# A change to a kernel

A Trainium2 kernel in raw Bass. Each change is traced through the code before it is run; then its result is given, and at the end why.

## The inputs

From the reference program:

~~~python
kernel_name = 'mk_decoder_postln_d1_seqx_r4_3c7790'
~~~

The reference program's inputs, by name, type and shape:

~~~text
x: float32 [4, 1024, 256]
ctx_768: float32 [4, 77, 192]
mask_BxS_bk0: bool [4, 1024]
L0_attn_Wqkv: float32 [768, 256]
L0_attn_Wout: float32 [256, 256]
L0_attn_Wpos: float32 [16, 4]
L0_attn_coeffs: float32 [4, 101]
L0_xattn_Wq: float32 [256, 256]
L0_xattn_Wkv: float32 [512, 192]
L0_ffn_Wg: float32 [8, 256]
L0_ffn_W1: float32 [8, 512, 256]
L0_ffn_b1: float32 [8, 512]
L0_ffn_A1: float32 [8, 16, 256]
L0_ffn_B1: float32 [8, 512, 16]
L0_ffn_W2: float32 [8, 256, 512]
L0_ffn_b2: float32 [8, 256]
L0_ffn_A2: float32 [8, 16, 512]
L0_ffn_B2: float32 [8, 256, 16]
L0_ffn_W3: float32 [8, 512, 256]
L0_ffn_b3: float32 [8, 512]
L0_ffn_A3: float32 [8, 16, 256]
L0_ffn_B3: float32 [8, 512, 16]
~~~

## The kernel

This version passes the check below. Parts that the changes do not touch are left out, as marked.

~~~python
import math
from contextlib import ExitStack
import numpy as np
import concourse.bass as bass
from concourse import mybir
F32 = mybir.dt.float32
BF16 = mybir.dt.bfloat16
I32 = mybir.dt.int32
U8 = mybir.dt.uint8
ALU = mybir.AluOpType
ACT = mybir.ActivationFunctionType
AXX = mybir.AxisListType.X
RMAX = bass.bass_isa.ReduceOp.max
P = 128
B, S, D = 4, 1024, 256
# ... lines 16 to 23 left out
CH = 512
NCH = T // CH
JT = S // P
# ... lines 27 to 35 left out
TT = CH // P
NTT = T // P
# ... lines 38 to 44 left out
def load_slots(eng, stack, rows, parts, hg, b, done):
    for slot, part in enumerate(parts):
        eng.dma_start(rows[slot * HD:(slot + 1) * HD, :, :], part_rows(stack, hg, b, part * HD, HD)).then_inc(done, 16)
# ... lines 48 to 53 left out
def load_heads(eng, io, sa, m):
    hg, b, i = m // B, m % B, m % 2
    q, k, v, loaded = sa["q"][i], sa["k"][i], sa["v"][i], sa["loaded"][i]
    load_slots(eng, io["qstack"], q, Q_PARTS, hg, b, loaded)
    eng.dma_start(q[ROWS:ROWS + 1, :, :], part_rows(io["qstack"], hg, b, NORM_ROW, 1)).then_inc(loaded, 16)
    load_slots(eng, io["kstack"], k, K_PARTS, hg, b, loaded)
    rows = io["vpad"].rearrange("(b j p) (g c) -> b g p j c", j=JT, p=P, c=P)
    eng.dma_start(v[:, :, :], rows[b, hg]).then_inc(loaded, 16)
HEAD_LOADS = 16 * (2 * SLOTS + 2)
def attention_space(nc, ctx):
    def sb(name, shape, dt=F32):
        return ctx.enter_context(nc.sbuf_tensor("sa_" + name, shape, dt))
    def sem(name):
        return ctx.enter_context(nc.semaphore("sa_" + name))
    return {
# ... lines 69 to 73 left out
        "loaded": [sem(f"loaded{i}") for i in range(2)],
# ... lines 75 to 83 left out
def front(nc, io, cc, cs, sa):
    with ExitStack() as ctx:
        def sb(name, shape, dt=F32):
            return ctx.enter_context(nc.sbuf_tensor("qp_" + name, shape, dt))
        def sem(name):
            return ctx.enter_context(nc.semaphore("qp_" + name))
# ... lines 90 to 127 left out
        block = ctx.enter_context(nc.Block())
# ... lines 129 to 135 left out
        def _(sp):
# ... lines 137 to 143 left out
            def store(c):
                for u in range(4):
                    dst = (io["kstack"] if u < 2 else io["qstack"])[u % 2]
# ... lines 147 to 154 left out
                for n in range(2):
                    sp.wait_ge(v_copied, 2 * c + n + 1)
                    rows = io["vpad"][bass.ds(c * CH + n * 2 * P, 2 * P), :]
# ... lines 158 to 183 left out
        def _(pe):
# ... lines 185 to 262 left out
                nc.tensor.matmul(ps_u[0][0:1, 0:8], k_top[0:8, 0:1], cc["ident"][0:8, 0:8], start=True, stop=True
                                 ).then_inc(kmax_mm, 1)
# ... lines 265 to 293 left out
        def _(act):
            for dst, name in ((coeffs, "coeffs"), (wpos, "wposT"), (ramp, "ramp")):
                act.dma_start(dst[:, :], io[name]).then_inc(small_loaded, 16)
            act.dma_start(onehot[:, :], io["onehot"]).then_inc(onehot_loaded, 16)
            def finish(c, u):
                act.wait_ge(rest_done, 4 * c + u + 1)
                nc.scalar.activation(parts[u][:, 1, :], rest[u][:, :], ACT.Copy).then_inc(mid_done, 1)
                if u >= 2:
                    act.wait_ge(norm_ready, 4 * c + u + 1)
                    nc.scalar.activation(norms[u - 2][:, :], ps_n[u % 2][0:8, :], ACT.Sqrt).then_inc(root_done, 1)
            for c in range(NCH):
                for u in range(4):
                    act.wait_ge(qk_ready, 4 * c + u + 1)
                    if c >= 1:
                        act.wait_ge(unit_stored[u], per_unit[u] * c)
                    nc.scalar.activation(parts[u][:, 0, :], ps_u[u][:, :], ACT.Copy).then_inc(hi_done, 1)
                    nc.scalar.activation(squares[u][:, :], ps_u[u][:, :], ACT.Square).then_inc(sq_done, 1)
                    if u >= 1:
                        finish(c, u - 1)
                finish(c, 3)
                if c == 1:
                    act.wait_ge(spare_drained, use["line3"] + 1)
                    nc.scalar.activation(factor, line[:, :], ACT.Exp, scale=0.25).then_inc(factor_done, 1)
            act.wait_ge(kmax_mm, 2)
            nc.scalar.activation(k_top[:, 2:3], ps_u[1][:, 0:1], ACT.Sqrt).then_inc(kmax_done, 1)
        @block.vector
        def _(dve):
# ... lines 321 to 423 left out
        def _(pool):
            for c in range(NCH):
                for u in range(4):
                    pool.wait_ge(mid_done, 4 * c + u + 1)
                    nc.gpsimd.tensor_tensor(parts[u][:, 2, :], rest[u][:, :], parts[u][:, 1, :],
                                            ALU.subtract).then_inc(lo_done, 1)
                if c == NCH - 2:
                    pool.wait_ge(spare_drained, use["shift"] + 1)
                    nc.gpsimd.tensor_tensor(cs["top"][:, 3:4], cs["top"][:, 2:3], cs["half"][:, :], ALU.pow
                                            ).then_inc(set_up, 1)
# ... lines 434 to 441 left out
def self_attention(nc, io, cc, sa):
    with ExitStack() as ctx:
        def sb(name, shape, dt=F32):
            return ctx.enter_context(nc.sbuf_tensor("sa_" + name, shape, dt))
        def sem(name):
            return ctx.enter_context(nc.semaphore("sa_" + name))
        RING, LAG = 4, 3
        q, k, v, loaded = sa["q"], sa["k"], sa["v"], sa["loaded"]
# ... lines 450 to 457 left out
        sum_scores, factor_scores, added, exp_done, factor_exp, weighted, pv_done = (
            sem(n) for n in ("sum_scores", "factor_scores", "added", "exp_done", "factor_exp", "weighted", "pv_done"))
        o_copied = sem("o_copied")
        o_stored = [sem(f"o_stored{i}") for i in range(2)]
        block = ctx.enter_context(nc.Block())
        @block.sync
        def _(sp):
            def load(m):
                sp.wait_ge(pv_done, STEPS * (m - 1))
                load_heads(sp, io, sa, m)
# ... lines 468 to 495 left out
        def _(pe):
            def scores(s):
                m, ih, jt = s // STEPS, (s // JT) % IH, s % JT
                if s % STEPS == 0:
                    pe.wait_ge(loaded[m % 2], HEAD_LOADS * (m // 2 + 1))
                for half in range(2):
# ... lines 502 to 505 left out
                    else:
                        n = sums_before(s, half)
                        into, ready = ps_sum[n % 2], sum_scores
                        if n >= 2:
                            pe.wait_ge(added, n - 1)
# ... lines 511 to 515 left out
            def values(s):
# ... lines 517 to 520 left out
                if is_factor(s, 1):
                    pe.wait_ge(weighted, factors_before(s) + 1)
# ... lines 523 to 532 left out
        def _(dve):
# ... lines 534 to 538 left out
            for s in range(NSTEP):
# ... lines 540 to 543 left out
                if s >= RING:
                    dve.wait_ge(pv_done, s - RING + 1)
                for half in range(2):
                    if not is_factor(s, half):
                        dve.wait_ge(sum_scores, sums_before(s, half) + 1)
                        nc.vector.tensor_tensor(probs[s % RING][:, 2 * half:2 * half + 2, :],
                                                ps_sum[sums_before(s, half) % 2][:, :, :],
                                                strips[hg % 2][:, 2 * half:2 * half + 2, c1 - CH:c1][:, :, ::-1],
                                                ALU.add).then_inc(added, 1)
# ... lines 553 to 560 left out
        def _(act):
            def exp_of_scores(s):
                act.wait_ge(factor_scores, factors_before(s) + 1)
                if s >= RING:
                    act.wait_ge(pv_done, s - RING + 1)
                nc.scalar.activation(probs[s % RING][:, 2:4, :], ps_factor[:, :, :], ACT.Exp,
                                     scale=0.25).then_inc(factor_exp, 1)
            def exp_of_sums(s):
                heads = 2 if is_factor(s, 1) else HPG
                act.wait_ge(added, sums_before(s, 0) + heads // 2)
                nc.scalar.activation(probs[s % RING][:, 0:heads, :], probs[s % RING][:, 0:heads, :], ACT.Exp,
                                     scale=0.25).then_inc(exp_done, 1)
            for s in range(NSTEP + 1):
                if s < NSTEP and is_factor(s, 1):
                    exp_of_scores(s)
                if s >= 1:
                    exp_of_sums(s - 1)
        @block.gpsimd
        def _(pool):
            for s in range(NSTEP):
                hg, ih, jt = s // (B * STEPS), (s // JT) % IH, s % JT
                c1 = STRIP - (ih * CH + (JT - 1 - jt) * P)
                if s % (B * STEPS) == 0:
                    pool.wait_ge(factors_loaded[hg % 2], 16 * (hg // 2 + 1))
                if is_factor(s, 1):
                    pool.wait_ge(factor_exp, factors_before(s) + 1)
                    nc.gpsimd.tensor_tensor(probs[s % RING][:, 2:4, :], probs[s % RING][:, 2:4, :],
                                            factors[hg % 2][:, :, c1 - CH:c1][:, :, ::-1], ALU.mult).then_inc(weighted, 1)
# ... lines 589 to 600 left out
def cross_constants(nc, ctx):
    arena = ctx.enter_context(nc.sbuf_tensor("arena", [P, ARENA], F32))
    space = CrossSpace(arena)
    cc = {
# ... lines 605 to 610 left out
        "flag": ctx.enter_context(nc.sbuf_tensor("flag", [P, 1], I32)),
        "w_loaded": ctx.enter_context(nc.semaphore("cross_w_loaded")),
        "den_loaded": ctx.enter_context(nc.semaphore("den_loaded")),
        "rec_done": ctx.enter_context(nc.semaphore("rec_done")),
        "rec_stored": ctx.enter_context(nc.semaphore("rec_stored")),
        "oc0_loaded": ctx.enter_context(nc.semaphore("oc0_loaded")),
        "x10_loaded": ctx.enter_context(nc.semaphore("x10_loaded")),
    }
    return cc
def cross_setup_space(nc, ctx):
    def sb(name, shape, dt=F32):
        return ctx.enter_context(nc.sbuf_tensor("cs_" + name, shape, dt))
# ... lines 623 to 631 left out
def load_cross_constants(act, io, cc, cs):
    for dst, name in ((cs["ctx_a"], "ctxT_a"), (cs["ctx_b"], "ctxT_b"), (cs["wkv_a"], "wkvT_a"),
# ... lines 634 to 636 left out
        act.dma_start(dst[:, :], io[name]).then_inc(cc["w_loaded"], 16)
    for dst, name in ((cc["wout"], "woutT"), (cc["wq"], "wqT"), (cc["wg"], "wgT")):
        act.dma_start(dst[:, :, :], io[name].rearrange("(k p) e -> p k e", p=P)).then_inc(cc["w_loaded"], 16)
# ... lines 640 to 652 left out
def moments_of(dve, nc, stats_done, stats_count, stats, moments, halves_done, before, done):
    gap = moments[:, :, 2]
    spread = moments[:, :, 3]
    dve.wait_ge(stats_done, stats_count)
    nc.vector.tensor_tensor(gap, stats[:, :, 1], stats[:, :, 4], ALU.subtract).then_inc(halves_done, 1)
    nc.vector.tensor_tensor(moments[:, :, 0:2], stats[:, :, 1:3], stats[:, :, 4:6], ALU.add).then_inc(halves_done, 1)
# ... lines 659 to 663 left out
    nc.vector.scalar_tensor_tensor(out=moments[:, :, 1], in0=moments[:, :, 1], scalar=1.0 / D, in1=spread,
                                   op0=ALU.mult, op1=ALU.add).then_inc(done, 1)
# ... lines 666 to 672 left out
        after, before = n >= 1, n + 1 < NCH
# ... lines 674 to 680 left out
def cross_block(nc, io, cc, x2_all, logits):
    with ExitStack() as ctx:
        def sb(name, shape, dt=F32):
            return ctx.enter_context(nc.sbuf_tensor("cb_" + name, shape, dt))
        def sem(name):
            return ctx.enter_context(nc.semaphore("cb_" + name))
        wout, wq, wg, ident, ones, mask = (cc[n] for n in ("wout", "wq", "wg", "ident", "ones", "mask"))
# ... lines 688 to 699 left out
        stats = [sb(f"stats{i}", [P, TT, 6]) for i in range(2)]
# ... lines 701 to 720 left out
        dve_done, var_done, rstd_done, rstd_masked_done = (
            sem(n) for n in ("dve_done", "var_done", "rstd_done", "rstd_masked_done"))
        var2_done, rstd2_done, normed2, verdict = (
            sem(n) for n in ("var2_done", "rstd2_done", "normed2", "verdict"))
        block = ctx.enter_context(nc.Block())
# ... lines 726 to 739 left out
        def _(sp):
            sp.dma_start(den[:, B - 1, :], den_rows(io, B - 1)).then_inc(cc["den_loaded"], 16)
            load_outputs(sp, io, oc[1], recb[1], 1, o_loaded[1])
            load_residual(sp, io, x1[1], 1, x_loaded[1])
            sp.wait_ge(cc["rec_done"], B)
            sp.dma_start(rec_rows(io, B - 1), rec[:, B - 1, :]).then_inc(cc["rec_stored"], 16)
            for n in range(2, NCH):
                wait_filled(sp, "project", n - 2, 1)
                if n == 2 * (B - 1):
                    sp.wait_ge(cc["rec_stored"], 16 * B)
                load_outputs(sp, io, oc[n % 2], recb[n % 2], n, o_loaded[n % 2])
                sp.wait_ge(kept, TT * (n - 1))
                sp.wait_ge(masked, TT * (n - 1))
                load_residual(sp, io, x1[n % 2], n, x_loaded[n % 2])
        @block.tensor
        def _(pe):
# ... lines 756 to 783 left out
            def logits_of(n, j):
# ... lines 785 to 790 left out
                for h in range(2):
                    rows = slice(32 * (2 * i + h), 32 * (2 * i + h) + 32)
# ... lines 793 to 874 left out
        def _(act):
# ... lines 876 to 893 left out
            def copy_outputs(n, g):
                use = OH + g
                act.wait_ge(att_filled, ATT * n + use + 1)
                nc.scalar.activation(oT[:, g, :], ps_att[use % 2][:, :], ACT.Copy).then_inc(att_drained[use % 2], 1)
# ... lines 898 to 922 left out
        def _(dve):
            done = [0]
            def counted_step(instruction):
                done[0] += 1
                instruction.then_inc(dve_done, 1)
                return done[0]
            nc.vector.memset(exponent[:, :], -0.5)
            nc.vector.memset(eps[:, :], EPS).then_inc(set_up, 1)
            def moments_of_tiles(last, stats, moments, done_at):
                gap, spread = moments[:, :, 2], moments[:, :, 3]
                dve.wait_ge(dve_done, last)
                gap_at = counted_step(nc.vector.tensor_tensor(gap, stats[:, :, 1], stats[:, :, 4], ALU.subtract))
                counted_step(nc.vector.tensor_tensor(moments[:, :, 0:2], stats[:, :, 1:3], stats[:, :, 4:6], ALU.add))
                dve.wait_ge(dve_done, gap_at)
                spread_at = counted_step(nc.vector.scalar_tensor_tensor(out=spread, in0=gap, scalar=0.25, in1=gap,
                                                                        op0=ALU.mult, op1=ALU.mult))
                dve.wait_ge(dve_done, spread_at)
                nc.vector.tensor_scalar(moments[:, :, 0], moments[:, :, 0], 0.5, None, ALU.mult)
                nc.vector.scalar_tensor_tensor(out=moments[:, :, 1], in0=moments[:, :, 1], scalar=1.0 / D, in1=spread,
                                               op0=ALU.mult, op1=ALU.add).then_inc(done_at, 1)
# ... lines 943 to 965 left out
            def divide(n):
                for s in range(TT):
# ... lines 968 to 971 left out
                    dve.wait_ge(dve_done, last)
# ... lines 973 to 981 left out
            def statistics2(n, summed):
                dve.wait_ge(dve_done, summed)
# ... lines 984 to 1004 left out
            for n in range(NCH):
                if n >= 1:
                    divide(n - 1)
                    summed = add_x1(n - 1)
# ... lines 1009 to 1026 left out
            summed = add_x1(NCH - 1)
# ... lines 1028 to 1031 left out
            dve.wait_ge(dve_done, last)
# ... lines 1033 to 1037 left out
            dve.wait_ge(dve_done, last)
            counted_step(nc.vector.tensor_scalar(cc["flag"][:, :], few[:, :], P - 0.5, None, ALU.is_lt))
        @block.gpsimd
        def _(pool):
# ... lines 1042 to 1045 left out
            def root1(n):
                pool.wait_ge(var_done, n + 1)
                nc.gpsimd.tensor_tensor(rstd[0][:, :], moments[0][:, :, 1], eps[:, :], ALU.add).then_inc(rstd_done, 1)
                pool.wait_ge(rstd_done, 2 * n + 1)
                nc.gpsimd.tensor_tensor(rstd[0][:, :], rstd[0][:, :], exponent[:, :], ALU.pow).then_inc(rstd_done, 1)
                pool.wait_ge(rstd_done, 2 * n + 2)
# ... lines 1052 to 1057 left out
            def root2(n):
                pool.wait_ge(var2_done, n + 1)
                nc.gpsimd.tensor_tensor(rstd[1][:, :], moments[1][:, :, 1], eps[:, :], ALU.add).then_inc(rstd2_done, 1)
# ... lines 1061 to 1076 left out
def exact_attention(nc, io, cc, x2_all, logits):
    with ExitStack() as ctx:
        def sb(name, shape, dt=F32):
            return ctx.enter_context(nc.sbuf_tensor("ex_" + name, shape, dt))
        def sem(name):
            return ctx.enter_context(nc.semaphore("ex_" + name))
        flag = cc["flag"]
        wout, wq, wg, mask, k_pad, v_all = (cc[n] for n in ("wout", "wq", "wg", "mask", "k_pad", "v_all"))
        ident = cc["ident"]
# ... lines 1086 to 1117 left out
        stats = sb("stats", [P, TT, 6])
# ... lines 1119 to 1140 left out
        block = ctx.enter_context(nc.Block())
        @block.sync
        def _(sp):
            needed = sp.value_load(flag[0:1, 0:1], min_val=0, max_val=1)
            with sp.If(needed > 0):
                sp.sem_inc(pv_done, 1)
                with sp.Fori(0, HG) as hg:
                    sp.wait_ge(pv_done, 1 + hg * (B * STEPS))
                    load_strips(sp, io, strips, hg).then_inc(strips_loaded, 16)
                    with sp.Fori(0, B) as b:
# ... lines 1151 to 1154 left out
                        sp.dma_start(v[:, :, :], io["vpad"].rearrange("(b j p) (g c) -> b g p j c", j=JT, p=P, c=P)[b, hg]
                                     ).then_inc(loaded, 16)
# ... lines 1157 to 1174 left out
        def _(pe):
            needed = pe.value_load(flag[0:1, 0:1], min_val=0, max_val=1)
            with pe.If(needed > 0):
# ... lines 1178 to 1180 left out
                with pe.Fori(0, HG * B) as g:
                    pe.wait_ge(loaded, 16 * (2 * SLOTS + 1) * g + 16 * (2 * SLOTS + 1))
                    for n in range(NM):
                        h, it = n // JT, n % JT
                        pe.wait_ge(maxed, 1 + NM * g + n)
                        if n == 0:
                            pe.wait_ge(added, 1 + 2 * STEPS * g)
# ... lines 1188 to 1192 left out
                    nc.tensor.transpose(ps_t[:, :], peaks[:, :], ident[:, :]).then_inc(turned, 1)
# ... lines 1194 to 1272 left out
        def _(dve):
            needed = dve.value_load(flag[0:1, 0:1], min_val=0, max_val=1)
            with dve.If(needed > 0):
                nc.vector.memset(k[ROWS:ROWS + SPLIT, :, :], 1.0).then_inc(ones_set, 1)
                with dve.Fori(0, HG) as hg:
                    with dve.Fori(0, B) as b:
                        g = hg * B + b
                        dve.wait_ge(strips_loaded, 16 * hg + 16)
                        for n in range(NM):
# ... lines 1282 to 1284 left out
                            nc.vector.tensor_tensor(work[:, 0:2, :].rearrange("p a c -> p (a c)"),
                                                    ps_s[0][:, :, :].rearrange("p a c -> p (a c)"),
                                                    strips[:, h, STRIP - c0 - S:STRIP - c0][:, ::-1], ALU.add).then_inc(logits_added, 1)
# ... lines 1288 to 1304 left out
                        for t in range(STEPS):
                            ih, jt = t // JT, t % JT
                            c0 = ih * CH + (JT - 1 - jt) * P
                            for half in range(2):
                                dve.wait_ge(scores_ready, 2 * (STEPS * g + t) + half + 1)
                                nc.vector.tensor_tensor(work[:, 2 * half:2 * half + 2, :], ps_s[half][:, :, :],
                                                        strips[:, 2 * half:2 * half + 2,
                                                               STRIP - c0 - CH:STRIP - c0][:, :, ::-1],
                                                        ALU.add).then_inc(added, 1)
# ... lines 1314 to 1317 left out
                with dve.Fori(0, B) as b:
                    for c in range(2):
# ... lines 1320 to 1325 left out
                        def normalise(src, dst, moment):
# ... lines 1327 to 1336 left out
                            nc.vector.tensor_scalar(moments[:, :, 1], moments[:, :, 1], EPS, None,
                                                    ALU.add).then_inc(dve_phase, 1)
# ... lines 1339 to 1353 left out
                        step(nc.vector.tensor_tensor(x1[:, :, :].rearrange("p t d -> p (t d)"),
                                                     ps_s[0][:, :, :].rearrange("p a c -> p (a c)"),
                                                     x1[:, :, :].rearrange("p t d -> p (t d)"), ALU.add))
                        normalise(x1, lambda t: x2_all[:, bass.ds(TT * n + t, 1), :].rearrange("p a d -> p (a d)"), 0)
                        nc.vector.tensor_tensor(x1m[:, :, :], x2_all[:, bass.ds(TT * n, TT), :],
# ... lines 1359 to 1377 left out
                        step(nc.vector.tensor_tensor(x1[:, :, :], x1[:, :, :], x2_all[:, bass.ds(TT * n, TT), :],
                                                     ALU.add))
                        normalise(x1, lambda t: x1m[:, t, :], 1)
                        step(nc.vector.tensor_tensor(x2_all[:, bass.ds(TT * n, TT), :], x1m[:, :, :], x1m[:, :, :], ALU.max))
# ... lines 1382 to 1389 left out
        @block.scalar
        def _(act):
            needed = act.value_load(flag[0:1, 0:1], min_val=0, max_val=1)
            with act.If(needed > 0):
                act.sem_inc(o_stored, 1)
                with act.Fori(0, HG * B) as g:
                    for t in range(STEPS):
                        act.wait_ge(added, 1 + 2 * (STEPS * g + t) + 2)
                        nc.scalar.activation(work[:, :, :], work[:, :, :], ACT.Exp, scale=0.25).then_inc(exp_done, 1)
                        if t % JT == JT - 1:
# ... lines 1400 to 1402 left out
                            nc.scalar.activation(o_out[:, :], ps_o[n][:, :], ACT.Copy).then_inc(o_copied, 1)
                with act.Fori(0, NCH) as n:
# ... lines 1405 to 1407 left out
                    nc.scalar.activation(xT[:, 0, :], ps_o[0][:, :], ACT.Copy)
                    nc.scalar.activation(xT[:, 1, :], ps_o[1][:, :], ACT.Copy).then_inc(act_phase, 1)
                    act.wait_ge(pe_phase, PE_PHASES * n + Q_READY)
                    nc.scalar.activation(qT[:, :, :], ps_s[1][:, :, :], ACT.Copy, scale=HD ** -0.5).then_inc(act_phase, 1)
                    for t in range(TT):
# ... lines 1413 to 1415 left out
                        for m in range(4):
                            last = nc.scalar.activation(pT[:, 4 * m:4 * m + 4, t * P:(t + 1) * P],
                                                        ps_s[m // 2][:NK, m % 2, :].rearrange("p (h t) -> p h t", h=4),
                                                        ACT.Copy)
                        last.then_inc(act_phase, 1)
                    act.wait_ge(pe_phase, PE_PHASES * n + O_READY)
                    for m in range(2):
                        last = nc.scalar.activation(oT[:, 2 * m:2 * m + 2, :], ps_s[m][:, :, :], ACT.Copy)
# ... lines 1424 to 1427 left out
                    nc.scalar.activation(x2T[:, 0, :], ps_o[0][:, :], ACT.Copy)
                    nc.scalar.activation(x2T[:, 1, :], ps_o[1][:, :], ACT.Copy).then_inc(act_phase, 1)
# ... lines 1430 to 1432 left out
def route_and_merge(nc, io, arena, x2_all, logits, weights, token_of, place_of, tile_expert, w1, w3, w2, b13,
                    ident):
    with ExitStack() as ctx:
        def sb(name, shape, dt=F32):
            return ctx.enter_context(nc.sbuf_tensor("ro_" + name, shape, dt))
        def sem(name):
            return ctx.enter_context(nc.semaphore("ro_" + name))
# ... lines 1440 to 1454 left out
        first, second, equal, key, rest, total, run, run2 = (
            space.take(P, NTT, E_) for _ in range(8))
# ... lines 1457 to 1462 left out
        ps_c = [ctx.enter_context(nc.psum_tensor(f"ro_c{i}", [P, NTT, E_], F32)) for i in range(2)]
        ps_m = [ctx.enter_context(nc.psum_tensor(f"ro_m{i}", [P, HID], F32)) for i in range(6)]
# ... lines 1465 to 1470 left out
        block = ctx.enter_context(nc.Block())
        @block.sync
        def _(sp):
            for dst, name in ((tri, "tri"), (ones, "all_ones"), (order, "order"), (slots, "slots"),
                              (lanes, "lanes"), (numbers, "numbers"), (dump, "dump")):
                sp.dma_start(dst[:, :], io[name]).then_inc(const_loaded, 16)
            for i in range(2):
                sp.wait_ge(cleared, i + 1)
                sp.dma_start(factors[i][0:R, :], io["factors"][i]).then_inc(factors_loaded[i], 16)
            sp.dma_start(io["x2_rows"].rearrange("(t p) d -> p t d", p=P), x2_all[:, :, :]).then_inc(x2_stored, 16)
            for dst, name in ((w1, "w1T"), (w3, "w3T"), (w2, "w2T")):
                sp.dma_start(dst[:, :, :, :], io[name].rearrange("e (k p) n -> p e k n", p=P)).then_inc(w_loaded, 16)
            sp.dma_start(b13[:, :, :, :].rearrange("p e a h -> p (e a h)"),
                         bass.AP(io["b13"].tensor, 0, [[0, P], [1, E_ * 2 * HID]])).then_inc(bias_loaded, 16)
            sp.dma_start(ident[:, :], io["ident"]).then_inc(bias_loaded, 16)
            with sp.Fori(0, E_ // 2 - 1) as pair:
                for i in range(2):
                    sp.wait_ge(low_rank, 6 * (2 * pair + i) + 6)
                    sp.dma_start(factors[i][0:R, :], io["factors"][2 * pair + i + 2]).then_inc(factors_loaded[i], 16)
            sp.wait_ge(bias_loaded, 32)
            sp.wait_ge(x2_stored, 16)
        @block.tensor
        def _(pe):
# ... lines 1494 to 1522 left out
        @block.scalar
        def _(act):
            act.wait_ge(difference, 1)
            nc.scalar.activation(e2[:, :], top2[:, :], ACT.Exp).then_inc(exp_done, 1)
        @block.vector
        def _(dve):
# ... lines 1529 to 1545 left out
            step(nc.vector.scalar_tensor_tensor(out=rest[:, :, :], in0=first[:, :, :], scalar=-3e38,
                                                in1=logits[:, :, :], op0=ALU.mult, op1=ALU.add))
            pick(rest[:, :, :], top2[:, :], second[:, :, :])
            nc.vector.tensor_tensor(equal[:, :, :], first[:, :, :], second[:, :, :], ALU.add).then_inc(chosen, 1)
            nc.vector.tensor_tensor(top2[:, :], top2[:, :], top1[:, :], ALU.subtract).then_inc(difference, 1)
            dve.wait_ge(exp_done, 1)
            step(nc.vector.tensor_scalar(best[:, :], e2[:, :], 1.0, None, ALU.add))
            step(nc.vector.reciprocal(weights[:, 0, :], best[:, :]))
            step(nc.vector.tensor_tensor(weights[:, 1, :], e2[:, :], weights[:, 0, :], ALU.mult))
            dve.wait_ge(counted, 1)
            step(nc.vector.tensor_copy(total[:, :, :], ps_c[1][:, :, :]))
            src, dst = total, run
            for shift in (1, 2, 4, 8, 16):
                nc.vector.tensor_copy(dst[:, 0:shift, :], src[:, 0:shift, :])
                step(nc.vector.tensor_tensor(dst[:, shift:, :], src[:, shift:, :], src[:, :NTT - shift, :], ALU.add))
                src, dst = dst, (run2 if dst is run else run)
            step(nc.vector.tensor_scalar(count_i[:, 0, :], src[:, NTT - 1, :], float(P - 1), None, ALU.add))
# ... lines 1563 to 1565 left out
            for shift in (1, 2, 4):
                nc.vector.tensor_copy(b[:, 0:shift], a[:, 0:shift])
                step(nc.vector.tensor_tensor(b[:, shift:], a[:, shift:], a[:, :E_ - shift], ALU.add))
# ... lines 1569 to 1573 left out
            step(nc.vector.tensor_tensor(key[:, :, :], ps_c[0][:, :, :], key[:, :, :], ALU.add))
            step(nc.vector.tensor_tensor(key[:, :, :], key[:, :, :], over_tiles(b[:, :]), ALU.add))
            for n, onehot in enumerate((first, second)):
                step(nc.vector.tensor_tensor(rest[:, :, :], key[:, :, :], onehot[:, :, :], ALU.mult))
                step(nc.vector.tensor_reduce(place[:, n, :], rest[:, :, :], AXX, ALU.add))
# ... lines 1579 to 1581 left out
            step(nc.vector.scalar_tensor_tensor(out=lane[:, :, :], in0=slot[:, :, :], scalar=-float(P),
                                                in1=place[:, :, :], op0=ALU.mult, op1=ALU.add))
# ... lines 1584 to 1595 left out
            step(nc.vector.tensor_reduce(owner[:, :], passed[:, :, :], AXX, ALU.add))
# ... lines 1597 to 1601 left out
            step(nc.vector.scalar_tensor_tensor(out=found[:, :], in0=number, scalar=-1.0, in1=second_choice[:, :],
                                                op0=ALU.add, op1=ALU.add))
# ... lines 1604 to 1606 left out
            step(nc.vector.scalar_tensor_tensor(out=found[:, :], in0=number, scalar=-1.0, in1=empty[:, :],
                                                op0=ALU.add, op1=ALU.add))
            step(nc.vector.tensor_copy(place_of[:, :], found[:, :]))
            dve.wait_ge(w_loaded, 48)
            with dve.Fori(0, E_) as e:
                for n in range(6):
# ... lines 1613 to 1618 left out
                    nc.vector.tensor_tensor(into, ps_m[n][:, :], into, ALU.add).then_inc(merged, 1)
        @block.gpsimd
        def _(pool):
            for i in range(2):
                nc.gpsimd.memset(factors[i][:, :], 0.0).then_inc(cleared, 1)
            pool.wait_ge(const_loaded, 112)
            for piece in range(2 * NTT // PIECE):
                cut, i = slice(piece * PIECE, (piece + 1) * PIECE), piece % 2
                pool.wait_ge(hot, piece + 1)
                nc.gpsimd.tensor_tensor(slot_hot[i][:, :, :], slot_hot[i][:, :, :],
                                        numbers[:, cut].unsqueeze(2).to_broadcast([P, PIECE, NT]),
                                        ALU.mult).then_inc(valued, 1)
def experts(nc, io, arena, token_of, place_of, tile_expert, w1, w3, w2, b13, ident):
    with ExitStack() as ctx:
        def sb(name, shape, dt=F32):
            return ctx.enter_context(nc.sbuf_tensor("xp_" + name, shape, dt))
        def sem(name):
            return ctx.enter_context(nc.semaphore("xp_" + name))
# ... lines 1637 to 1646 left out
        ps_h = [ctx.enter_context(nc.psum_tensor(f"xp_ps_h{i}", [P, 2, HID], F32)) for i in range(2)]
        ps_x = ctx.enter_context(nc.psum_tensor("xp_ps_x", [P, KT, P], F32))
        ps_g = ctx.enter_context(nc.psum_tensor("xp_ps_g", [P, KH, P], F32))
        ps_y = ctx.enter_context(nc.psum_tensor("xp_ps_y", [P, 512], F32))
# ... lines 1651 to 1655 left out
        block = ctx.enter_context(nc.Block())
# ... lines 1657 to 1661 left out
        @block.sync
        def _(sp):
            sp.dma_start(b2[:, :, :].rearrange("p e d -> p (e d)"),
                         bass.AP(io["b2"].tensor, 0, [[0, P], [1, E_ * D]])).then_inc(b2_loaded, 16)
            for i in range(2):
                sp.wait_ge(y_stored[i], 16 * ((NT + 1 - i) // 2))
        @block.gpsimd
        def _(pool):
            def gather(s):
                if s >= 2:
                    pool.wait_ge(x_turned, s - 1)
                pool.indirect_dma_start(out=x[s % 2][:, :], out_offset=None, in_=io["x2_rows"],
                                        in_offset=bass.IndirectOffsetOnAxis(token_of[:, s:s + 1], 0)
                                        ).then_inc(x_loaded[s % 2], 16)
            def scatter(s):
                pool.wait_ge(y_done, 1 + s + 1)
                pool.indirect_dma_start(out=io["y_places"], out_offset=bass.IndirectOffsetOnAxis(place_of[:, s:s + 1], 0),
                                        in_=y[s % 2][:, :], in_offset=None).then_inc(y_stored[s % 2], 16)
            for s in range(NT + 5):
                if s < NT:
                    gather(s)
                if s >= 5:
                    scatter(s - 5)
        @block.tensor
        def _(pe):
            pe.sem_inc(y_done, 1)
            def turn_x(s, parity, pair):
                pe.wait_ge(x_loaded[parity % 2], 16 * pair + 16)
                pe.wait_ge(x_copied, s)
                for k in range(KT):
                    last = nc.tensor.transpose(ps_x[:, k, :], x[parity % 2][:, k * P:(k + 1) * P], ident[:, :])
                last.then_inc(x_turned, 1)
            def hidden(s, parity):
                e = pe.value_load(tile_expert[0:1, bass.ds(s, 1)], min_val=0, max_val=E_ - 1)
                pe.wait_ge(x_copied, s + 1)
                for n, w in enumerate((w1, w3)):
# ... lines 1698 to 1701 left out
            def turn_g(s, parity):
                pe.wait_ge(g_done, s + 1)
                pe.wait_ge(g_copied, s)
                for k in range(KH):
                    last = nc.tensor.transpose(ps_g[:, k, :], g[parity % 2][:, k * P:(k + 1) * P], ident[:, :])
# ... lines 1707 to 1739 left out
        @block.scalar
        def _(act):
            def copy_x(s, parity):
                act.wait_ge(x_turned, s + 1)
                nc.scalar.activation(xT[parity % 2][:, :, :], ps_x[:, :, :], ACT.Copy).then_inc(x_copied, 1)
            def copy_g(s, parity):
                act.wait_ge(g_turned, s + 1)
                nc.scalar.activation(gT[parity % 2][:, :, :], ps_g[:, :, :], ACT.Copy).then_inc(g_copied, 1)
            def silu(s, parity):
                act.wait_ge(biased, s + 1)
                nc.scalar.activation(h[parity % 2][:, 0, :], h[parity % 2][:, 0, :], ACT.Silu).then_inc(silu_done, 1)
            def head():
                copy_x(0, 0)
                copy_x(1, 1)
                silu(0, 0)
                copy_x(2, 0)
                copy_g(0, 0)
                silu(1, 1)
            def body(s, parity):
                copy_x(s + 2, parity)
                copy_g(s, parity)
                silu(s + 1, parity + 1)
            def tail():
                for s in range(NT - 3, NT):
                    if s + 2 < NT:
                        copy_x(s + 2, s)
                    copy_g(s, s)
                    if s + 1 < NT:
                        silu(s + 1, s + 1)
            pipeline(act, head, body, tail)
        @block.vector
        def _(dve):
            def gate(s):
                i = s % 2
                e = dve.value_load(tile_expert[0:1, s:s + 1], min_val=0, max_val=E_ - 1)
                dve.wait_ge(h_ready, s + 1)
                nc.vector.tensor_tensor(h[i][:, :, :], ps_h[i][:, :, :], b13[:, e, :, :], ALU.add).then_inc(biased, 1)
                dve.wait_ge(silu_done, s + 1)
                nc.vector.tensor_tensor(g[i][:, :], h[i][:, 0, :], h[i][:, 1, :], ALU.mult).then_inc(g_done, 1)
            def out(s):
                i = s % 2
                e = dve.value_load(tile_expert[0:1, s:s + 1], min_val=0, max_val=E_ - 1)
                dve.wait_ge(y_ready, s + 1)
                if s >= 2:
                    dve.wait_ge(y_stored[i], 16 * (s // 2))
                nc.vector.tensor_tensor(y[i][:, :], ps_y[:, 0:D], b2[:, e, :], ALU.add).then_inc(y_done, 1)
            gate(0)
            gate(1)
            dve.wait_ge(b2_loaded, 16)
            for s in range(1, NT):
                if s + 1 < NT:
# ... lines 1791 to 1806 stand in the diff
        offset = [sb(f"offset{i}", [P, TT]) for i in range(2)]
# ... lines 1808 to 1856 stand in the diff
            def counted_step(instruction):
                done[0] += 1
                instruction.then_inc(dve_done, 1)
                return done[0]
            nc.vector.memset(exponent[:, :], -0.5)
# ... lines 1862 to 1878 stand in the diff
                counted_step(nc.vector.tensor_tensor(moments[i][:, :, 0:2], stats[i][:, :, 1:3], stats[i][:, :, 4:6],
                                                     ALU.add))
                dve.wait_ge(dve_done, gap_at)
                spread_at = counted_step(nc.vector.scalar_tensor_tensor(out=spread, in0=gap, scalar=0.25, in1=gap,
                                                                        op0=ALU.mult, op1=ALU.mult))
                dve.wait_ge(dve_done, spread_at)
                nc.vector.tensor_scalar(moments[i][:, :, 0], moments[i][:, :, 0], -0.5, None, ALU.mult)
                nc.vector.scalar_tensor_tensor(out=moments[i][:, :, 1], in0=moments[i][:, :, 1], scalar=1.0 / D,
                                               in1=spread, op0=ALU.mult, op1=ALU.add).then_inc(var_done, 1)
        @block.gpsimd
        def _(pool):
            pool.wait_ge(exponent_set, 1)
            for c in range(NCH):
                i = c % 2
                pool.wait_ge(var_done, c + 1)
                if c >= 2:
                    pool.wait_ge(normed, c - 1)
                nc.gpsimd.tensor_tensor(rstd[i][:, :], moments[i][:, :, 1], eps[:, :], ALU.add).then_inc(rstd_done, 1)
                pool.wait_ge(rstd_done, 2 * c + 1)
                nc.gpsimd.tensor_tensor(rstd[i][:, :], rstd[i][:, :], exponent[:, :], ALU.pow).then_inc(rstd_done, 1)
                pool.wait_ge(rstd_done, 2 * c + 2)
                nc.gpsimd.tensor_tensor(offset[i][:, :], moments[i][:, :, 0], rstd[i][:, :],
                                        ALU.mult).then_inc(offset_done, 1)
def decoder_layer(nc, io):
    def scratch(name, shape, dt=F32):
        io[name] = nc.dram_tensor(name, shape, dt).ap()
# ... lines 1905 to 1909 left out
    scratch("oT", [HG, P, T])
    scratch("rec", [H, T])
    scratch("x2_rows", [T, D])
    scratch("y_places", [2 * T + 2 * P, D])
    io["out"] = io["out"].rearrange("b s d -> (b s) d")
    with ExitStack() as outer:
        cc = cross_constants(nc, outer)
        with ExitStack() as attention:
            sa = attention_space(nc, attention)
            with ExitStack() as early:
                cs = cross_setup_space(nc, early)
                front(nc, io, cc, cs, sa)
            self_attention(nc, io, cc, sa)
        def sb(name, shape, dt=F32):
            return outer.enter_context(nc.sbuf_tensor(name, shape, dt))
        x2_all = sb("x2_all", [P, NTT, D])
        logits = sb("logits", [P, NTT, E_])
        cross_block(nc, io, cc, x2_all, logits)
        exact_attention(nc, io, cc, x2_all, logits)
        weights = sb("weights", [P, 2, NTT])
# ... lines 1930 to 1945 stand in the diff
    proto = np.linspace(0.0, 1.0, RES).astype(np.float32)
    ramp = np.zeros((TAPS, RES), np.float32)
    for tap in range(TAPS):
        ramp[tap, tap:] = proto[:RES - tap]
    p = np.arange(P)
    return {
        "onehot": (np.arange(RES)[:, None] == index[None, :]).astype(np.float32),
        "ramp": ramp,
        "ident": np.eye(P, dtype=np.float32),
        "parity": (p[:, None] // HD % 2 == np.arange(2)[None, :]).astype(np.float32),
        "same16": (p[:, None] // HD == p[None, :] // HD).astype(np.float32),
        "block8": (p[:, None] // HD == np.arange(8)[None, :]).astype(np.float32),
        "members": (p[:, None] % 8 == np.arange(8)[None, :]).astype(mybir.dt.np(BF16)),
        "tri": (p[:, None] < p[None, :]).astype(np.float32),
        "all_ones": np.ones((P, P), np.float32),
        "order": np.tile(np.arange(E_, 0, -1, dtype=np.float32), (P, 1)),
        "slots": np.tile(np.arange(NT, dtype=np.float32), (P, 1)),
        "lanes": np.tile(np.arange(P, dtype=np.float32), (P, 1)),
        "numbers": np.arange(1, 2 * T + 1, dtype=np.float32).reshape(2 * NTT, P).T,
        "dump": (2 * T + P * (np.arange(NT)[None, :] % 2) + p[:, None] + 1).astype(np.float32),
# ... lines 1966 to 1991 left out
    arrays, io = {}, {}
    for name, a in {**laid_out(**{k: np.asarray(v) for k, v in inputs.items()}), **constants()}.items():
        arrays[name] = np.ascontiguousarray(a)
        io[name] = nc.dram_tensor(name, a.shape, mybir.dt.from_np(a.dtype), kind="ExternalInput").ap()
# ... lines 1996 to 1998 left out
~~~

## The check

Each version is built for the chip and then run in the instruction-level simulator with its race detector on. The run must end, and the outputs must be finite and agree with the reference within bounds. A version can fail by a data race, a semaphore race, a deadlock, NaN or inf, wrong values, a read of memory that it has not written, or a refusal by the build. The simulator fills memory that was never written with NaN and refuses most reads of bytes that still belong to an earlier tile.

## Change 1, to the kernel above

~~~diff
--- before.py
+++ after.py
@@ -1791,16 +1791,16 @@
                     gate(s + 1)
                 out(s - 1)
             out(NT - 1)
-def combine(nc, io, x2_all, weights):
+def combine(nc, io, x2_all, weights, ident):
     with ExitStack() as ctx:
         def sb(name, shape, dt=F32):
             return ctx.enter_context(nc.sbuf_tensor("co_" + name, shape, dt))
         def sem(name):
             return ctx.enter_context(nc.semaphore("co_" + name))
         RING = 4
-        ya = [sb(f"ya{i}", [P, TT, D]) for i in range(RING)]
-        yb = [sb(f"yb{i}", [P, TT, D]) for i in range(RING)]
-        out = [sb(f"out{i}", [P, TT, D]) for i in range(2)]
+        y = [sb(f"y{c}", [P, 2, TT, D]) for c in range(NCH)]
+        out = [sb(f"out{i}", [P, TT, D]) for i in range(RING)]
+        diagonal = [sb(f"diagonal{c}", [P, 2, TT, P]) for c in range(NCH)]
         stats = [sb(f"stats{i}", [P, TT, 6]) for i in range(2)]
         moments = [sb(f"moments{i}", [P, TT, 4]) for i in range(2)]
         rstd = [sb(f"rstd{i}", [P, TT]) for i in range(2)]
@@ -1808,49 +1808,61 @@
         exponent = sb("exponent", [P, TT])
         eps = sb("eps", [P, TT])
         loaded = [sem(f"loaded{i}") for i in range(RING)]
-        exponent_set, weighted, summed, dve_done, var_done, rstd_done, offset_done, normed = (
-            sem(n) for n in ("exponent_set", "weighted", "summed", "dve_done", "var_done", "rstd_done", "offset_done",
+        ps = [ctx.enter_context(nc.psum_tensor(f"co_ps{i}", [P, TT, D], F32)) for i in range(RING)]
+        exponent_set, spread_out, mixed, summed, dve_done, var_done, rstd_done, offset_done, normed = (
+            sem(n) for n in ("exponent_set", "spread_out", "mixed", "summed", "dve_done", "var_done", "rstd_done", "offset_done",
                              "normed"))
-        stored = [sem(f"stored{i}") for i in range(2)]
+        stored = [sem(f"stored{i}") for i in range(RING)]
         block = ctx.enter_context(nc.Block())
         @block.sync
         def _(sp):
             def load(c):
-                for n, dst in enumerate((ya, yb)):
+                for n in range(2):
                     rows = io["y_places"][n * T + c * CH:n * T + (c + 1) * CH, :]
-                    sp.dma_start(dst[c % RING][:, :, :], rows.rearrange("(t p) d -> p t d", p=P)
-                                 ).then_inc(loaded[c % RING], 16)
-            for c in range(RING):
+                    sp.dma_start(y[c][:, n, :, :], rows.rearrange("(t p) d -> p t d", p=P)).then_inc(loaded[c % RING], 16)
+            for c in range(NCH):
+                if c >= RING:
+                    sp.wait_ge(loaded[c % RING], 32 * (c // RING))
                 load(c)
             for c in range(NCH):
-                if c + RING < NCH:
-                    sp.wait_ge(summed, c + 1)
-                    load(c + RING)
                 sp.wait_ge(normed, c + 1)
                 sp.dma_start(io["out"][c * CH:(c + 1) * CH, :].rearrange("(t p) d -> p t d", p=P),
-                             out[c % 2][:, :, :]).then_inc(stored[c % 2], 16)
-            for i in range(2):
-                sp.wait_ge(stored[i], 16 * NCH // 2)
+                             out[c % RING][:, :, :]).then_inc(stored[c % RING], 16)
+            for i in range(RING):
+                sp.wait_ge(stored[i], 16 * NCH // RING)
+        @block.tensor
+        def _(pe):
+            for c in range(NCH):
+                pe.wait_ge(spread_out, c + 1)
+                pe.wait_ge(loaded[c % RING], 32 * (c // RING + 1))
+                if c >= RING:
+                    pe.wait_ge(summed, c - RING + 1)
+                for t in range(TT):
+                    for n in range(2):
+                        last = nc.tensor.matmul(ps[c % RING][:, t, :], diagonal[c][:, n, t, :], y[c][:, n, t, :],
+                                                start=(n == 0), stop=(n == 1))
+                last.then_inc(mixed, 1)
         @block.scalar
         def _(act):
-            def weight(c):
-                act.wait_ge(loaded[c % RING], 32 * (c // RING + 1))
-                for n, y in enumerate((ya, yb)):
+            def spread(c):
+                for n in range(2):
                     for t in range(TT):
-                        last = nc.scalar.activation(y[c % RING][:, t, :], y[c % RING][:, t, :], ACT.Copy,
+                        last = nc.scalar.activation(diagonal[c][:, n, t, :], ident[:, :], ACT.Copy,
                                                     scale=weights[:, n, c * TT + t:c * TT + t + 1])
-                last.then_inc(weighted, 1)
+                last.then_inc(spread_out, 1)
             def normalise(c):
                 act.wait_ge(offset_done, c + 1)
                 for t in range(TT):
-                    last = nc.scalar.activation(out[c % 2][:, t, :], out[c % 2][:, t, :], ACT.Identity,
+                    last = nc.scalar.activation(out[c % RING][:, t, :], out[c % RING][:, t, :], ACT.Identity,
                                                 bias=offset[c % 2][:, t:t + 1], scale=rstd[c % 2][:, t:t + 1])
                 last.then_inc(normed, 1)
-            weight(0)
+            AHEAD = 4
+            for c in range(AHEAD):
+                spread(c)
             for c in range(NCH):
-                if c + 1 < NCH:
-                    weight(c + 1)
                 normalise(c)
+                if c + AHEAD < NCH:
+                    spread(c + AHEAD)
         @block.vector
         def _(dve):
             done = [0]
@@ -1862,17 +1874,16 @@
             nc.vector.memset(eps[:, :], EPS).then_inc(exponent_set, 1)
             for c in range(NCH):
                 i = c % 2
-                dve.wait_ge(weighted, c + 1)
-                added = counted_step(nc.vector.tensor_tensor(ya[c % RING][:, :, :], ya[c % RING][:, :, :],
-                                                             yb[c % RING][:, :, :], ALU.add))
-                if c >= 2:
-                    dve.wait_ge(stored[i], 16 * (c // 2))
-                dve.wait_ge(dve_done, added)
-                nc.vector.tensor_tensor(out[i][:, :, :], ya[c % RING][:, :, :], x2_all[:, c * TT:(c + 1) * TT, :],
+                dve.wait_ge(mixed, c + 1)
+                if c >= RING:
+                    dve.wait_ge(stored[c % RING], 16 * (c // RING))
+                nc.vector.tensor_tensor(out[c % RING][:, :, :], ps[c % RING][:, :, :], x2_all[:, c * TT:(c + 1) * TT, :],
                                         ALU.add).then_inc(summed, 1)
                 dve.wait_ge(summed, c + 1)
                 for t in range(TT):
-                    last = counted_step(nc.vector.bn_stats(stats[i][:, t, :], out[i][:, t, :]))
+                    last = counted_step(nc.vector.bn_stats(stats[i][:, t, :], out[c % RING][:, t, :]))
+                if c >= 2:
+                    dve.wait_ge(offset_done, c - 1)
                 gap, spread = moments[i][:, :, 2], moments[i][:, :, 3]
                 dve.wait_ge(dve_done, last)
                 gap_at = counted_step(nc.vector.tensor_tensor(gap, stats[i][:, :, 1], stats[i][:, :, 4], ALU.subtract))
@@ -1930,16 +1941,16 @@
         token_of = sb("token_of", [P, NT], U32)
         place_of = sb("place_of", [P, NT], U32)
         tile_expert = sb("tile_expert", [1, NT], I32)
+        ident = sb("ffn_ident", [P, P])
         with ExitStack() as inner:
             w1 = inner.enter_context(nc.sbuf_tensor("w1", [P, E_, KT, HID], F32))
             w3 = inner.enter_context(nc.sbuf_tensor("w3", [P, E_, KT, HID], F32))
             w2 = inner.enter_context(nc.sbuf_tensor("w2", [P, E_, HID // P, D], F32))
             b13 = inner.enter_context(nc.sbuf_tensor("ffn_b13", [P, E_, 2, HID], F32))
-            ident = inner.enter_context(nc.sbuf_tensor("ffn_ident", [P, P], F32))
             route_and_merge(nc, io, cc["arena"], x2_all, logits, weights, token_of, place_of, tile_expert,
                             w1, w3, w2, b13, ident)
             experts(nc, io, cc["arena"], token_of, place_of, tile_expert, w1, w3, w2, b13, ident)
-        combine(nc, io, x2_all, weights)
+        combine(nc, io, x2_all, weights, ident)
 def constants():
     dist = np.abs(np.arange(2 * S) - (S - 1)).astype(np.float32)
     index = np.clip(np.round(dist / np.float32(S - 1) * np.float32(RES - 1)).astype(np.int32), 0, RES - 1)
~~~

### Trace

1. Hunks in order.
- `combine` gains the parameter `ident`. `ya`, `yb` become `y`, eight tensors [P, 2, 4, 256]. `out` grows from two slots to four. `diagonal` adds eight tensors [P, 2, 4, 128].
- PSUM `ps` is new: four tensors [P, 4, 256]. Semaphore `weighted` goes; `spread_out` and `mixed` arrive; `stored` becomes four.
- sync: all eight loads run up front, guarded by `loaded` itself; stores use `out[c % RING]`.
- tensor: a new block with eight matmuls per c.
- scalar: `weight` becomes `spread`, four ahead of `normalise`.
- vector: one add from PSUM; `stored[c % RING]` from c = 4; new wait on `offset_done`.
- `decoder_layer`: `ffn_ident` moves from `inner` to `sb(...)`, and is passed on.

2. Sizes. T = 4096, so NCH = 8, TT = 4. `y` is 2·4·256·4 = 8192 bytes a partition, 64 KiB for eight. `out` is 4 × 4 KiB = 16 KiB. `diagonal` is 4096 bytes each, 32 KiB. The three make 112 KiB against 40 KiB before. `x2_all` is 32·256·4 = 32 KiB, and `ident` 512 bytes. The usable limit is about 208 KiB. ARENA and the lines defining it are left out, so the total cannot be formed. The inner weights, which leave before `combine`, already share the earlier phase with the arena and `x2_all`. About 60 KiB remain for the arena and small tensors; nothing printed shows an excess.

3. PSUM. Each `ps[i]` is 4·256·4 = 4096 bytes, two banks; four tensors take exactly the eight banks. Does anything else hold PSUM then? The PSUM tensors of `route_and_merge` and `experts` are entered on their own stacks, closed by then, and the visible outer allocations are SBUF. A matmul output `ps[c % RING][:, t, :]` is 256 columns, 1 KiB: t = 0, 1 lie in the first bank, t = 2, 3 in the second. No output crosses a bank.

4. Accumulation flags. The order is t = 0 n = 0 start, n = 1 stop, then t = 1 n = 0 start. The Trainium skill's PSUM page says a starting matmul clears written-bits over the whole bank and not its data. When t = 1 starts, group t = 0 has already ended, so its sum stays. Two groups are never open together, because t is the outer loop. The suspicion of a lost partial sum is answered by that nesting.

5. Values. `diagonal[c][:, n, t, :]` is `ident` times a per-partition `scale`, so entry [k, m] is w[k] when k = m and zero otherwise. As the stationary operand it yields out[m, :] = w[m]·y[m, :], summed over n = 0, 1. The weight index `c * TT + t` is as before. Operands are fp32 in SBUF with 128 partitions; output goes to PSUM in fp32, legal. Could zero times NaN leak between rows? The rows loaded are 0 to 2T−1 of `y_places`, which the scatters fill and `y_stored` waits for at the end of `experts`.

6. `ident`. Who writes the moved tensor? `sp.dma_start(ident[:, :], io["ident"])` in `route_and_merge`, with `sp.wait_ge(bias_loaded, 32)` at that block's end. It is now allocated outside `inner`, before w1, and so is alive in `combine`. `sb` defaults to F32, the former dtype. `experts` only reads it in the printed lines.

7. Loads. `loaded[c % RING]` rises by 32 per c. For c = 0..3 no wait; c = 4 waits `loaded[0]` ≥ 32, meaning both DMAs of c = 0 are complete. c = 7 waits `loaded[3]` ≥ 32. So can the tensor engine's wait for 32 be met by a mixture of chunks? Chunk 4's increments are issued only after 32 was reached, so no. For c = 4 it waits 64, which is every increment. Each `y[c]` is written once; no reuse exists.

8. Tensor against vector. c = 4 writes `ps[0]` after `pe.wait_ge(summed, 1)`: the add of c = 0 has read it. c = 7 waits 4, the add of c = 3. Vector's read of c waits `mixed` ≥ c + 1, attached to the last matmul; the TensorE page says matmuls complete in program order. The vector and tensor engines therefore never meet in the same bank. The add has one PSUM input and one SBUF input, which is allowed.

9. `spread_out`. ScalarE does spread 0..3, normalise(0), spread(4), ..., normalise(3), spread(7), then normalise 4..7. The count reaches c + 1 only at chunk c, with eight activations in FIFO order. Is there a cycle? Tensor c = 4 needs spread(4), which needs normalise(0), needing `offset_done` 1, needing vector c = 0, needing `mixed` 1: that needs spread(0) and load 0 only. Likewise c = 7 hangs on normalise(3), four behind. No cycle.

10. `out` slots. Vector c = 4 writes `out[0]` after `stored[0]` ≥ 16, the store of c = 0, itself after `normed` 1. c = 7 waits `stored[3]` ≥ 16. Final waits are 16·8//4 = 32 each, two stores per slot. The in-place normalise of c follows `offset_done` c + 1, downstream of the bn_stats reads through `dve_done`, `var_done` and the pool chain.

11. The removed wait. Formerly `stored[i]` from c = 2 also guarded `moments[i]`, which gpsimd reads. Now `dve.wait_ge(offset_done, c - 1)` stands before the gap write: at c = 2 it waits 1, at c = 7 it waits 6, the offset of chunk 5. Both gpsimd reads, columns 1 and 0, are finished by then. `var_done` behind that count also orders the uncounted scalings of columns 0 and 1.

12. `stats[i]`. bn_stats now comes before that wait. At c = 2 it rewrites `stats[0]`, last read by the counted add into columns 0:2 at c = 0. Was that completion observed? At c = 1 `dve.wait_ge(dve_done, last)` covers all earlier counts, that add included. Ordered. `rstd` and `offset` keep `pool.wait_ge(normed, c - 1)` from c = 2.

13. Weighing. No fault emerged. The riskiest new access is the write of `moments[i]` with two-deep slots beneath a four-deep `out`; `dve.wait_ge(offset_done, c - 1)` closes it. Residual doubt is the unseen arena size in the SBUF sum. The forecast is that the version passes.

Verdict before the run: it passes the check (chance of passing: 86 in 100).

### Result

The version passed the check. It also gave the right result on a Trainium2 chip.

## Why change 1 passed

A near version failed with a data race:

~~~text
RaceCondition: Single-core race (core 0)
WRITE(co_moments0) without proper synchronization with prior op READ(co_moments0) which is Pool instruction #442, but this WRITE is only synchronized with Pool instructions through #439.
Prior Instruction I-21611 :  PL TensorTensor wait:S[co_rstd_done]>=2 out=[dt.float32@co_offset0_set:[[4, 128], [1, 4]]] in=[dt.float32@co_moments0_set:[[16, 128], [4, 4]], dt.float32@co_rstd0_set:[[4, 128], [1, 4]]] op=AluOpType.mult  update:S[co_offset_done]++1
[cut]
~~~

From that version to this one:

~~~diff
--- before.py
+++ after.py
@@ -1883,4 +1883,6 @@
                 for t in range(TT):
                     last = counted_step(nc.vector.bn_stats(stats[i][:, t, :], out[c % RING][:, t, :]))
+                if c >= 2:
+                    dve.wait_ge(offset_done, c - 1)
                 gap, spread = moments[i][:, :, 2], moments[i][:, :, 3]
                 dve.wait_ge(dve_done, last)
~~~

The easiest place to break was `moments[i]`, which stays two deep while `out` grows to four. Before the change, `dve.wait_ge(stored[i], 16 * (c // 2))` from c = 2 stood for the store of chunk c − 2. That store follows `normed`, which follows `offset_done`, so it also proved that Pool had finished reading the moments slot. The new `stored[c % RING]` starts at c = 4 and speaks of chunk c − 4, so it no longer covers chunk c − 2.

`dve.wait_ge(offset_done, c - 1)` restores the cover: at c = 2 it waits for 1, the offset of chunk 0.

The near version lacks only those two lines. Its message names Pool's read of `co_moments0` in the multiply into `co_offset0` that waits for `co_rstd_done` 2, which is chunk 0. The writer is not named. It is likely the c = 2 add into `moments[i][:, :, 0:2]`, since that multiply reads column 0 and the gap write goes to column 2. The rule comes from the message: a write must be synchronized with the earlier read.

Elsewhere, `pe.wait_ge(summed, c - RING + 1)` keeps TensorE off a PSUM slot until the vector add has read it.

The trace in hindsight. The forecast was right. Step 11 decided it: the removed `stored[i]` wait had guarded `moments[i]`, and the `offset_done` wait replaces it. The values recount, 1 at c = 2 and 6 at c = 7, the latter being chunk 5. Step 12 rightly shows that `stats[i]` needs no such wait.

Step 2 could not form the SBUF total because ARENA is left out; the build's acceptance settles that space sufficed. Step 5 took the filling of all 2T rows from scatters whose `place_of` values are partly in left-out lines; the passing run supports it for these inputs.

To carry over. When one buffer's ring is deepened and its reuse wait moves with it, check every other buffer still at the old depth that the old wait protected indirectly, and find the wait that now covers its last reader on another engine.
